# A change to a kernel

A Trainium2 kernel in raw Bass for eight cores. Each change is traced through the code before it is run; then its result is given, and at the end why.

## The inputs

From the reference program:

~~~python
kernel_name = 'mk_adaln_d2_jaxref_r8_97a993'
~~~

The reference program's inputs, by name, type and shape, before any split over the cores:

~~~text
L0_attn_seq: float32 [2, 1024, 128]
L0_attn_g_norm: float32 [128]
L0_attn_W_qkv: float32 [128, 3072]
L0_attn_W_out: float32 [1024, 128]
L0_attn_pm: float32 [2, 16, 16, 64]
L0_ffn_gate_w: float32 [64, 128]
L0_ffn_gate_bias: float32 [64]
L0_ffn_Wg: float32 [64, 88, 128]
L0_ffn_Wu: float32 [64, 88, 128]
L0_ffn_Wd: float32 [64, 128, 88]
L0_ffn_Sg: float32 [176, 128]
L0_ffn_Su: float32 [176, 128]
L0_ffn_Sd: float32 [128, 176]
L0_c: float32 [2, 128]
L0_wmod: float32 [128, 768]
L1_attn_norm_w: float32 [128]
L1_attn_op_w: float32 [128, 128]
L1_attn_op_b: float32 [128]
L1_attn_f_in_w: float32 [514, 64]
L1_attn_f_conv_w: float32 [384, 4]
L1_attn_f_conv_b: float32 [384]
L1_attn_f_dt_bias: float32 [2]
L1_attn_f_A_log: float32 [2]
L1_attn_f_D: float32 [2]
L1_attn_f_gnorm_w: float32 [128]
L1_attn_f_outp_w: float32 [64, 128]
L1_attn_b_in_w: float32 [514, 64]
L1_attn_b_conv_w: float32 [384, 4]
L1_attn_b_conv_b: float32 [384]
L1_attn_b_dt_bias: float32 [2]
L1_attn_b_A_log: float32 [2]
L1_attn_b_D: float32 [2]
L1_attn_b_gnorm_w: float32 [128]
L1_attn_b_outp_w: float32 [64, 128]
L1_ffn_w_router: float32 [128, 16]
L1_ffn_b_router: float32 [16]
L1_ffn_w1: float32 [512, 128]
L1_ffn_b1: float32 [512]
L1_ffn_w2: float32 [128, 512]
L1_ffn_b2: float32 [128]
L1_c: float32 [2, 128]
L1_wmod: float32 [128, 768]
~~~

## The kernel

This version passes the check below. Parts that the changes do not touch are left out, as marked.

~~~python
from contextlib import ExitStack
import numpy as np
import concourse.bass as bass
from concourse import mybir
F32 = mybir.dt.float32
F32R = mybir.dt.float32r
BF16 = mybir.dt.bfloat16
ALU = mybir.AluOpType
ACT = mybir.ActivationFunctionType
AX = mybir.AxisListType
P = 128
CORES, SPLIT_BATCH = 8, 2
BATCH, SEQ = 1, 1024
QUARTERS = CORES // SPLIT_BATCH
OWN = SEQ // QUARTERS
TOK = BATCH * SEQ
TILES = TOK // P
BLK = 256
MBLK = 512
BANK = 512
BLKS = TOK // BLK
HEADS, DH, SEG, PM = 16, 64, 64, 16
PAIRS = HEADS // 2
KEYS = SEG + PM
ITER = 256
ITERS = TOK // ITER
SEGS = ITER // SEG
QG = 4
UNITS = (ITER // P) * HEADS // QG
EXPERTS, FF, GROUPS, TOPG = 64, 88, 8, 4
GSIZE = EXPERTS // GROUPS
CHUNKS = EXPERTS * FF // P + 2
# ... lines 33 to 40 left out
    def sb(name, shape, dt=F32):
        return ctx.enter_context(nc.sbuf_tensor(prefix + name, shape, dt))
# ... lines 43 to 47 left out
    def sem(name):
        return ctx.enter_context(nc.semaphore(prefix + name))
# ... lines 50 to 52 left out
        _, _, sem = alloc(nc, ctx)
        s_x, s_pad = sem("g_x"), sem("g_pad")
# ... lines 55 to 72 left out
def stage_norm(nc, g, tag, layer, half, rms=None, residual=None, loads=(), splits=(), copies=()):
    norms = 2 if rms else 1
    scale, shift = (1, 0) if half == 0 else (4, 3)
    with ExitStack() as ctx:
        sb, ps, sem = alloc(nc, ctx)
        D, XN, SQ = (sb(tag + n, [P, TOK]) for n in ("D", "XN", "SQ"))
        ST, R = sb(tag + "ST", [P, norms, TILES]), sb(tag + "R", [P, norms, TILES])
        RH, RL = (sb(tag + n, [P, norms, TILES], F32R) for n in ("RH", "RL"))
        DH, DL = (sb(tag + n, [P, 2, BLK], F32R) for n in ("DH", "DL"))
        d_ps, ms_ps, r_ps = (ps.banks(tag + n, 2, BLK) for n in ("d_ps", "ms_ps", "r_ps"))
        s_cent, s_d, s_sq, s_ms, s_root, s_inv = (sem(tag + n) for n in ("cent", "d", "sq", "ms", "root", "inv"))
        s_r, s_ap, s_h = (sem(tag + n) for n in ("r", "ap", "h"))
# ... lines 85 to 88 left out
        TB = BLK // P
# ... lines 90 to 248 left out
def stage_attention(nc, d, g, a):
    with ExitStack() as ctx:
        sb, ps, sem = alloc(nc, ctx)
# ... lines 252 to 254 left out
        T = sb("T", [P, 2, 2, ITER])
        S = sb("S", [P, 2, 2, ITER])
        Q = sb("Q", [P, 2, PAIRS, ITER])
        K = sb("K", [P, 2, PAIRS, SEGS, KEYS])
        MX, NM = sb("MX", [P, 2, QG]), sb("NM", [P, 2, QG])
# ... lines 260 to 264 left out
        s_bank = ps("s_bank", [P, 2, 512])
        pt_bank = ps("pt_bank", [P, 2, QG, P])
        o_bank = ps("o_bank", [P, QG, P])
        qk_bank = ps("qk_bank", [P, 2, 2, ITER])
# ... lines 269 to 301 left out
        def _(pe):
# ... lines 303 to 362 left out
            def first():
# ... lines 364 to 403 left out
        def _(dve):
# ... lines 405 to 440 left out
            def first():
# ... lines 442 to 459 left out
        def _(pool):
# ... lines 461 to 477 left out
            def first():
# ... lines 479 to 490 left out
        def _(act):
            nc.scalar.preload_act_table(ACT.Exp)
            def exponent(it, u):
# ... lines 494 to 497 left out
                for j in range(QG):
                    ins = nc.scalar.activation(PR[:, u % 4, j, :], s_bank[:, u % 2, j * KEYS:(j + 1) * KEYS], ACT.Exp,
                                               scale=DH ** -0.5, bias=NM[:, u % 2, j:j + 1])
# ... lines 501 to 526 left out
            def first():
# ... lines 528 to 555 left out
    r.gate, r.gbias = sb("gate", [P, EXPERTS]), sb("gbias", [P, EXPERTS])
    return r, [(r.gate[:, :], d["gateT"]), (r.gbias[:, :], d["gbias"])]
RING, AHEAD, TBS = 4, 2, 2
# ... lines 559 to 564 left out
def stage_route(nc, d, g, r, e):
    with ExitStack() as ctx:
        sb, ps, sem = alloc(nc, ctx)
        gate, gbias = r.gate, r.gbias
# ... lines 569 to 572 left out
        M1, CNT, M2 = (sb(n, [P, TILES, GROUPS]) for n in ("M1", "CNT", "M2"))
# ... lines 574 to 576 left out
        WS, WR = sb("WS", [P, TILES]), sb("WR", [P, TILES])
# ... lines 578 to 648 left out
            def step(ins, wait=True):
                nonlocal n
                ins.then_inc(s_v, 1)
                n += 1
                if wait:
                    dve.wait_ge(s_v, n)
# ... lines 655 to 701 left out
def stage_experts(nc, d, g, e):
# ... lines 703 to 706 left out
    with ExitStack() as ctx:
        sb, ps, sem = alloc(nc, ctx)
        W, WH, WL = e.W, e.WH, e.WL
        zero = sb("zero", [P, MBLK], BF16)
        SG, TT = e.SG, sb("TT", [P, 2, MBLK])
# ... lines 712 to 716 left out
        s_g, s_u, s_silu, s_t = e.s_g, e.s_u, e.s_silu, e.s_t
        s_z, s_rb, s_hh, s_hi, s_lo, s_down, s_out = (
            sem("e_" + n) for n in ("z", "rb", "hh", "hi", "lo", "down", "out"))
        def runs(eng, body):
            for half in range(HALVES):
                n0 = half * CHUNKS
                def one(i, k):
# ... lines 724 to 854 left out
        sb, _, _ = alloc(nc, ctx)
        g.RT = sb("RT", [P, TOK], F32R)
        g.Hh, g.Hl = sb("Hh", [P, TOK], F32R), sb("Hl", [P, TOK], F32R)
        _, ps, sem = alloc(nc, ctx)
# ... lines 859 to 862 left out
        e.s_wh, e.s_wl, e.s_g, e.s_u, e.s_silu, e.s_t = (sem("e_" + n) for n in ("wh", "wl", "g", "u", "silu", "t"))
        e.SG, e.TP = sb("SG", [P, 2, MBLK]), sb("TP", [P, EARLY, MBLK])
# ... lines 865 to 891 left out
        sb, ps, sem = alloc(nc, ctx)
# ... lines 893 to 984 left out
            def step(ins):
                nonlocal n
                ins.then_inc(s_v, 1)
                n += 1
                dve.wait_ge(s_v, n)
# ... lines 990 to 1021 left out
def stage_mamba_scan(nc, g, m):
    SEQS, STEPS, SLOTS = DIRS * BATCH, SEQ // P, 4
    with ExitStack() as ctx:
        sb, ps, sem = alloc(nc, ctx)
# ... lines 1026 to 1035 left out
        d_ps = ps("dd_ps", [P, 2, 4, P])
        y_ps = ps("y_ps", [P, 2, 4, P])
        yt_ps = ps("yt_ps", [P, 2, 4, P])
        (s_z, s_cp, s_ar, s_t, s_d, s_ed, s_bt, s_gm, s_dx, s_ds, s_mt, s_y, s_y1, s_y2, s_h1, s_h2, s_yt, s_yev) = (
            sem("s_" + n) for n in ("z", "cp", "ar", "t", "d", "ed", "bt", "gm", "dx", "ds", "mt", "y", "y1", "y2", "h1",
                                    "h2", "yt", "yev"))
        block = ctx.enter_context(nc.Block())
        def early(U, n=2):
# ... lines 1044 to 1047 left out
        def at(i, q, n=P):
            return bass.ds(tile(i, q) * n, n)
        def units(eng, body, tail):
            def step(i):
                for q in range(SEQS):
                    body(i, q, i * SEQS + q)
# ... lines 1054 to 1194 left out
def stage_mamba_output(nc, g, m):
    with ExitStack() as ctx:
        sb, ps, sem = alloc(nc, ctx)
        wp, op = m.wp, m.op
        YG = sb("YG", [P, DIRS, TOK])
        SQ = sb("oSQ", [P, 2, BLK])
        CAT = sb("CAT", [P, 2, BLK])
        ms_ps, r_ps = ps.banks("oms", 2, BLK), ps.banks("or", 2, BLK)
        cat_ps, o_ps = ps.banks("cat_ps", 2, BLK), ps.banks("oo_ps", 2, BLK)
        s_dl = sem("o_dl")
        s_g1, s_g2, s_sq, s_ms, s_st, s_r, s_b, s_yn, s_cat, s_cc, s_o, s_out = (
            sem("o_" + n) for n in ("g1", "g2", "sq", "ms", "st", "r", "b", "yn", "cat", "cc", "o", "out"))
        ITEMS = DIRS * BLKS
        TB = BLK // P
        ST, R = sb("oST", [P, ITEMS, TB]), sb("oR", [P, ITEMS, TB])
        RH, RL = sb("oRH", [P, ITEMS, TB], F32R), sb("oRL", [P, ITEMS, TB], F32R)
        DH, DL = sb("oDH", [P, 2, TB, P], F32R), sb("oDL", [P, 2, TB, P], F32R)
# ... lines 1212 to 1253 left out
        def _(act):
# ... lines 1255 to 1260 left out
            def root(n):
# ... lines 1262 to 1272 left out
        def _(pool):
            def gate(n):
# ... lines 1275 to 1311 left out
                    nc.vector.scalar_tensor_tensor(out=g.Y[:, cols(n)], in0=o_ps[:, blk % 2, :], scalar=g.vec["op_b"],
                                                   in1=g.H[:, cols(n)], op0=ALU.add, op1=ALU.add).then_inc(s_out, 1)
# ... lines 1314 to 1316 left out
        sb, _, _ = alloc(nc, ctx)
# ... lines 1318 to 1328 left out
    f.w1, f.b1, f.w2 = sb("w1", [P, HID1]), sb("b1", [P, HID1 // P]), sb("w2", [P, HID1 // P, P])
# ... lines 1330 to 1333 left out
def stage_ffn(nc, g, f, out):
    CH = HID1 // P
    with ExitStack() as ctx:
        sb, ps, sem = alloc(nc, ctx)
        wr, br, b1, w2, sel, identb = f.wr, f.br, f.b1, f.w2, f.sel, f.identb
# ... lines 1339 to 1348 left out
        s_lg, s_v, s_exp, s_mt, s_mev, s_h, s_hr, s_mb, s_hm, s_y, s_yb, s_x, s_out = (
# ... lines 1350 to 1399 left out
        def _(act):
# ... lines 1401 to 1403 left out
            for J in range(JOBS):
# ... lines 1405 to 1408 left out
                nc.scalar.activation(HR[:, J % CH, cols(J // CH)], h_ps[:, J % 4, :], ACT.Relu,
                                     bias=b1[:, J % CH:J % CH + 1]).then_inc(s_hr, 1)
# ... lines 1411 to 1414 left out
            for b in range(BLKS):
                act.wait_ge(s_y, b + 1)
                nc.scalar.activation(g.Y[:, cols(b)], y_ps[:, b % 2, :], ACT.Identity, bias=g.vec["b2"]).then_inc(s_yb, 1)
        @block.vector
        def _(dve):
            n = 0
            def step(ins, wait=True):
                nonlocal n
                ins.then_inc(s_v, 1)
                n += 1
                if wait:
                    dve.wait_ge(s_v, n)
            for b in range(BLKS):
                dve.wait_ge(s_hr, b + 1)
                step(nc.vector.tensor_tensor(Hl[:, cols(b)], g.H[:, cols(b)], Hh[:, cols(b)], ALU.subtract), wait=False)
# ... lines 1430 to 1453 left out
            for b in range(BLKS):
                batch = b * BLK // SEQ
                dve.wait_ge(s_yb, b + 1)
                nc.vector.scalar_tensor_tensor(out=g.X[:, cols(b)], in0=g.Y[:, cols(b)],
                                               scalar=g.mod[:, 1, 5, batch:batch + 1], in1=g.X[:, cols(b)],
                                               op0=ALU.mult, op1=ALU.add).then_inc(s_x, 1)
            for q in range(QUARTERS):
                dve.wait_ge(s_x, BLKS + q)
                quarter = g.X[:, q * OWN:(q + 1) * OWN]
                if q == 0:
                    nc.vector.tensor_scalar(g.H[:, 0:OWN], quarter, g.mine[:, 0:1], None, ALU.mult).then_inc(s_x, 1)
                else:
                    nc.vector.scalar_tensor_tensor(out=g.H[:, 0:OWN], in0=quarter, scalar=g.mine[:, q:q + 1],
                                                   in1=g.H[:, 0:OWN], op0=ALU.mult, op1=ALU.add).then_inc(s_x, 1)
FFN_STEPS = BLKS + 11 + 2 * TILES
VECS = ("g_norm", "norm_w", "op_b", "b2", "gn_f", "gn_b", "D_f", "D_b")
def general_path(nc, d, g, out):
    with ExitStack() as ctx:
        sb, _, _ = alloc(nc, ctx)
        g.X, g.H = (sb(n, [P, TOK]) for n in ("X", "H"))
        g.Y = sb("Y", [P, max(TOK, 2 * HEADS * DH)])
        g.U = sb("U", [P, TOK + ITER])
# ... lines 1476 to 1485 left out
        with ExitStack() as scope:
            sb, _, sem = alloc(nc, scope)
            m, loads = mamba_loads(d, g, sb, sem)
            stage_norm(nc, g, "n2", 1, 0, rms=(g.vec["norm_w"], g.eps5), residual=(0, 5), loads=loads,
# ... lines 1490 to 1495 left out
HALO = 4
WIN = OWN + 2 * HALO
WT = 88
WTILES = WIN // WT
SPAN = SEG + OWN + HALO
ST0 = 108
SPAN_TILES = SPAN // ST0
HALO_KEYS = SEG + HALO
# ... lines 1504 to 1510 stand in the diff
        nc.tensor.matmul(bank, g.still[:, 0:P], g.still[:, 0:BANK], start=True, stop=True, skip_group_check=True)
def window_start(d, g, nc, w, a):
    n = SPAN
# ... lines 1514 to 1527 stand in the diff
        sp.dma_start(wmod[:, 0, 0:2 * P], d["wmod"][:, 0, 0:2 * P]).then_inc(a.s_shift_scale, 16)
        sp.dma_start(a.wqk[:, 0:4, :].rearrange("p a b -> p (a b)"), d["wqi"][:, 0:4 * P]).then_inc(a.s_first_items, 16)
        sp.dma_start(a.cs[:, :, :], d["cs_span"]).then_inc(a.s_cs, 16)
        sp.dma_start(g.vecs[:, :], d["vecs"]).then_inc(s_vec, 16)
# ... lines 1532 to 1543 left out
    def scalar_program(act):
        act.dma_start(ct[:, :, :], d["ct"]).then_inc(s_c, 16)
        act.dma_start(g.ident[:, :], d["ident"]).then_inc(s_id, 16)
        nc.scalar.preload_act_table(ACT.Silu)
        act.wait_ge(s_c, 16)
        nc.scalar.activation(st[:, :, :], ct[:, :, :], ACT.Silu).then_inc(s_silu, 1)
        nc.scalar.preload_act_table(ACT.Sqrt)
        act.wait_ge(s_d, 1)
# ... lines 1552 to 1578 stand in the diff
        fill(nc, g, fill_ps, START_FILL[0])
# ... lines 1580 to 1595 stand in the diff
    def vector_program(dve):
        nc.vector.memset(g.still[:, :], 0.0).then_inc(s_one, 1)
        nc.vector.memset(g.eps[:, 0:1], 1e-5)
        nc.vector.memset(g.eps[:, 1:2], float(np.finfo(np.float32).eps))
# ... lines 1600 to 1621 stand in the diff
    vector_program(nc.vector)
def window_attention_buffers(sb, ps, sem):
    a = Shared()
    a.sb, a.sem = sb, sem
# ... lines 1626 to 1632 left out
    a.s_bank = ps("s_bank", [P, 2, BANK])
    a.pt_bank = ps("pt_bank", [P, 2, QG * P])
    a.o_bank = ps("o_bank", [P, BANK])
    a.qk_bank = ps.banks("qk_bank", 2, SPAN)
    a.v_bank = ps("v_bank", [P, BANK])
    a.s_wmod = [sem(f"a_wmod{layer}") for layer in range(2)]
    a.s_shift_scale, a.s_first_items, a.s_items, a.s_cs, a.s_csk, a.s_pmk, a.s_wv, a.s_mask, a.s_pmv, a.s_wo, a.s_xr, a.s_u = (
        sem("a_" + n) for n in ("shift_scale", "first_items", "items", "cs", "csk", "pmk", "wv", "mask", "pmv", "wo", "xr", "u"))
    return a
def window_attention(nc, g, w, a, e, prefetch):
    STEPS, QUARTER, HALO_STEP, RING = 9, 4, 7, 3
    LATE = 6
    ITEMS = 4 * QUARTER
# ... lines 1646 to 1649 left out
    MOD_STEPS, MOD_PART = (4, 5), 4
    SLOT = P + 2 * HALO
    HK = HALO_KEYS + PM
    with ExitStack() as ctx:
        sb, _, sem = alloc(nc, ctx, "own_")
        TURNS = 4
        T, S = sb("T", [P, TURNS, SPAN]), sb("S", [P, TURNS, SPAN])
# ... lines 1657 to 1662 left out
        s_bank, pt_bank, o_bank, qk_bank, v_bank = a.s_bank, a.pt_bank, a.o_bank, a.qk_bank, a.v_bank
# ... lines 1664 to 1667 left out
        s_mod, s_gate, s_zero = sem("a_mod"), sem("a_gate"), sem("a_zero")
        y_ps = qk_bank[:, 1, 0:WIN]
        mod = g.mod[:, :, :, :].rearrange("p l v o -> p (l v o)")
# ... lines 1671 to 1711 left out
        def _(pe):
# ... lines 1713 to 1795 left out
            def modulation(part):
                if part:
                    pe.wait_ge(s_vev, evicted(len(V_PARTS)))
                for n in range(MOD_PART * part, MOD_PART * (part + 1)):
# ... lines 1800 to 1802 left out
                    to = mod_ps[0][:, n:n + 1] if part == 0 else mod_ps[1][:, n - MOD_PART:n - MOD_PART + 1]
# ... lines 1804 to 1952 left out
        def _(act):
# ... lines 1954 to 1980 left out
            nc.scalar.activation(K[:, :, :, SEG:KEYS], a.pmk[:, :, :].unsqueeze(2).broadcast_to([P, PAIRS, OWN // SEG, PM]), ACT.Copy,
                                 scale=-(DH ** -0.5)).then_inc(s_pm, 1)
# ... lines 1983 to 2029 left out
SHARED_CHUNKS = 2
# ... lines 2031 to 2040 left out
    loads, at = [], e.load_of.index(first)
# ... lines 2042 to 2046 left out
def window_moe_buffers(nc, d, sb, sem):
# ... lines 2048 to 2051 left out
    e.gate, e.gbias = sb("gate", [P, EXPERTS]), sb("gbias", [P, EXPERTS])
    e.s_w = [sem(f"e_w{k}") for k in range(len(EARLY_LOADS + LATE_LOADS))]
    e.s_small, e.s_wh, e.s_wl = sem("e_small"), sem("e_wh"), sem("e_wl")
    small = [(e.gate[:, :], d["gateT"], e.s_small), (e.gbias[:, :], d["gbias"], e.s_small), (e.sel[:, :], d["spread"], e.s_small)]
# ... lines 2056 to 2065 left out
def window_experts(nc, d, g, w, e, m, f):
    n, RING, T = WIN, DEPTH + 4, WT
    shape = [T, WTILES, EXPERTS]
    with ExitStack() as ctx:
        sb, ps, sem = alloc(nc, ctx, "own_")
        D, XN, SQ = (sb("w1" + k, [P, n]) for k in ("D", "XN", "SQ"))
        ST, R = sb("w1ST", [T, WTILES]), sb("w1R", [T, WTILES])
# ... lines 2073 to 2079 left out
        T8, WS, WR = sb("T8", [T, WTILES, 8]), sb("WS", [T, WTILES]), sb("WR", [T, WTILES])
        RT, RB = sb("RT", [EXPERTS, n]), sb("RB", [P, SPREADS, n])
        W_late = sb("W_late", [P, sum(LATE_LOADS), 3, P])
        SG, TP = sb("SG", [P, 3, n]), sb("TP", [P, RING, n])
# ... lines 2084 to 2090 left out
        d_ps, r_ps, ms_ps = g_ps[:, 0, :], u_ps[:, 0, :], u_ps[0:T, 2, 0:WTILES]
        s_d, s_sq, s_ms, s_root, s_inv, s_r, s_ap = (sem("w1" + k) for k in ("d", "sq", "ms", "root", "inv", "r", "ap"))
        s_hf, s_high, s_low = sem("r_hf"), sem("r_high"), sem("r_low")
        s_lg, s_sig, s_v, s_route, s_tr, s_rt, s_sp, s_rb = (sem("r_" + k) for k in ("lg", "sig", "v", "route", "tr", "rt", "sp", "rb"))
        s_g, s_u, s_uc, s_silu, s_t, s_hh, s_down = (sem("r_" + k) for k in ("g", "u", "uc", "silu", "t", "hh", "down"))
# ... lines 2096 to 2162 left out
            def step(ins, last=True):
                nonlocal done
                ins.then_inc(s_v, 1)
                done += 1
                if last:
                    dve.wait_ge(s_v, done)
# ... lines 2169 to 2235 left out
        def _(pe):
            def gate_up(c):
                pe.wait_ge(e.s_wl, c + 1)
                if c >= 3:
                    pe.wait_ge(s_silu, c if c in PACED else c - 2)
# ... lines 2241 to 2243 left out
                three_parts(nc, u_ps[:, c % 3, :], *parts(c, 1), Hh[:, :], Hl[:, :]).then_inc(s_u, 1)
# ... lines 2245 to 2262 left out
            nc.tensor.matmul(d_ps, g.center[:, :], w.X[:, :], start=True, stop=True).then_inc(s_d, 1)
            fill(nc, g, acc[:, :], FILL[1])
            pe.wait_ge(s_sq, 1)
            for t in range(WTILES):
                mm = nc.tensor.matmul(ms_ps[:, t:t + 1], SQ[:, t * T:(t + 1) * T], g.mean_col[:, :], start=True, stop=True)
            mm.then_inc(s_ms, 1)
            fill(nc, g, acc[:, :], FILL[1])
            pe.wait_ge(s_inv, 1)
# ... lines 2271 to 2273 left out
            mm.then_inc(s_r, 1)
# ... lines 2275 to 2290 left out
OWN_AT = slice(HALO, HALO + OWN)
OTILES = OWN // P
# ... lines 2293 to 2306 left out
def window_ffn_buffers(d, sb, sem):
    f = Shared()
    f.wr, f.br = sb("wr", [P, BLOCKS16]), sb("br", [P, BLOCKS16])
    f.w1, f.b1, f.w2 = sb("w1", [P, HID1]), sb("b1", [P, HID1 // P]), sb("w2", [P, HID1 // P, P])
    f.identb = sb("fidentb", [P, P], BF16)
    f.s_load = sem("f_load")
    pairs = [(f.wr[:, :], d["wr"]), (f.br[:, :], d["br"]), (f.w1[:, :], d["w1s"]), (f.b1[:, :], d["b1s"]),
# ... lines 2314 to 2320 stand in the diff
        W, T, WS, n, TS, CH = WIN, WT, WTILES, OWN, OTILES, HID1 // P
# ... lines 2322 to 2327 stand in the diff
        KEPT, BAD, F = sb("KEPT", shape), sb("BAD", [P, 1]), sb("F", [1, 2])
        XBC, SZ = sb("XBC", [P, DIRS, 3, n]), sb("SZ", [P, DIRS, n])
        BC, XZ, XZ2, YN = (sb(k, [P, DIRS, n]) for k in ("BC", "XZ", "XZ2", "YN"))
        half = sb("half", [P, 2])
        per = [P, DIRS, TS, 2]
        S, S2, WT2 = sb("S_tok", per), sb("S2_tok", per), sb("WT2", per)
        MS, OST, OR = (sb(k, [P, DIRS, TS]) for k in ("oMS", "oST", "oR"))
        XH, XF = sb("XH", [P, n]), sb("XF", [P, n])
        D3, XN3, SQ3 = (sb("w3" + k, [P, n]) for k in ("D", "XN", "SQ"))
        ST3, R3 = sb("w3ST", [P, TS]), sb("w3R", [P, TS])
        w1a, wra, b1s, brs, gb2 = sb("w1a", [P, HID1]), sb("wra", [P, BLOCKS16]), sb("b1s", [P, CH]), sb("brs", [P, BLOCKS16]), sb("gb2", [P, 1])
        routes = [P, TS, BLOCKS16]
        V, MX, SM, RC = sb("fV", routes), sb("fMX", [P, TS]), sb("fSM", [P, TS]), sb("fRC", [P, TS])
        PA, PR = (sb(k, [P, TS, BLOCKS16 + FTOP]) for k in ("PA", "fPR"))
        T8, MK = sb("fT8", [P, TS, 8]), sb("MK", [P, TS, P], BF16)
        HR = sb("HR", [P, CH, n])
# ... lines 2344 to 2364 stand in the diff
        s_d3, s_o, s_sq3, s_ms3, s_st3, s_r3, s_sp3, s_xn3, s_x3, s_wa = (
            sem("w3" + k) for k in ("d", "o", "sq", "ms", "st", "r", "sp", "xn", "x3", "wa"))
        s_lg, s_fv, s_l, s_exp, s_mk, s_hp, s_hr, s_mb, s_hm, s_y, s_x = (
# ... lines 2368 to 2370 left out
        shift, scale, gate = (g.mod[:, 1, k, 0:1] for k in range(3))
        shift3, scale3, gate3 = (g.mod[:, 1, k, 0:1] for k in range(3, 6))
        def flag(engine):
            return nc.values_load(g.general[0:1, 0:1], engines=[engine.engine], min_val=0, max_val=1)
        def job(J, dr):
            return bank[2 * (J % 3) + dr][:, 0:n]
# ... lines 2377 to 2382 left out
        def sync_program(sp):
            sp.wait_ge(s_general, 1)
            g.is_general["sync"] = flag(nc.sync)
            sp.wait_ge(s_x, 1)
# ... lines 2387 to 2394 left out
            nc.gpsimd.tensor_tensor(w1a[:, :], f.w1[:, :], scale3.broadcast_to([P, HID1]), ALU.mult).then_inc(s_wa, 1)
            pool.wait_ge(s_general, 1)
            g.is_general["gpsimd"] = flag(nc.gpsimd)
# ... lines 2398 to 2408 stand in the diff
                    pe.wait_ge(s_idm, 1)
                for t in range(WS):
                    mm = nc.tensor.matmul(r_ps[k][:, t * T:(t + 1) * T], R[:, k, t:t + 1].broadcast_to([T, P]),
                                          IDM[:, t, :] if k else g.ident[0:T, 0:T], start=True, stop=True)
                mm.then_inc(s_r, 1)
            pad(0)
            nc.tensor.matmul(d_ps, g.center[:, :], w.X[:, :], start=True, stop=True).then_inc(s_d, 1)
            for dr in range(DIRS):
# ... lines 2417 to 2435 stand in the diff
            mm.then_inc(s_dt, 1)
            for J, c in enumerate(JOBS):
                if J:
                    pe.wait_ge(s_job, J)
                if J == 2:
                    pe.wait_ge(s_zev, 2 * DIRS)
                if J == 3:
                    pe.wait_ge(s_ev, DIRS)
                if c == 3:
                    for dr in range(DIRS):
                        mm = nc.tensor.matmul(job(J, dr), m.wz[rows(dr), :], w.U[rows(dr), OWN_AT], start=True, stop=True)
# ... lines 2447 to 2454 left out
            for dr in range(DIRS):
                pe.wait_ge(s_bcp, dr + 1)
                for t in range(TS):
                    mm = nc.tensor.matmul(bc_ps[:, dr, t:t + 1], BC[:, dr, tile(t)], g.ones[:, 0:1], start=True, stop=True)
            mm.then_inc(s_bc, 1)
            pe.wait_ge(s_xh, 1)
# ... lines 2461 to 2503 left out
            pad(8)
            pe.wait_ge(s_mk, 1)
            pe.wait_ge(s_x3, 1)
            for t in range(TS):
# ... lines 2508 to 2512 left out
            for c in range(CH):
                pe.wait_ge(s_hm, c + 1)
                mm = nc.tensor.matmul(y_ps, f.w2[:, c, :], HR[:, c, :], start=(c == 0), stop=(c == CH - 1))
            mm.then_inc(s_y, 1)
        def scalar_program(act):
            act.wait_ge(s_d, 1)
            nc.scalar.activation(SQ[:, :], d_ps, ACT.Square).then_inc(s_sq, 1)
            act.wait_ge(s_zt, 1)
# ... lines 2521 to 2533 stand in the diff
            nc.scalar.activation(LN[:, :, :], W1[:, :, :], ACT.Ln).then_inc(s_act, 1)
            nc.scalar.preload_act_table(ACT.Silu)
            for J, c in enumerate(JOBS):
                act.wait_ge(s_job, J + 1)
                for dr in range(DIRS):
                    if c < 3:
                        nc.scalar.activation(XBC[:, dr, c, :], job(J, dr), ACT.Silu, bias=m.cb[:, dr, c:c + 1]).then_inc(s_ev, 1)
                    else:
                        nc.scalar.activation(SZ[:, dr, :], job(J, dr), ACT.Silu).then_inc(s_ev, 1)
            for dr in range(DIRS):
                act.wait_ge(s_xz, dr + 1)
                nc.scalar.activation(XZ2[:, dr, :], XZ[:, dr, :], ACT.Square).then_inc(s_y2q, 1)
            nc.scalar.preload_act_table(ACT.Sqrt)
            act.wait_ge(s_oms, 2)
            nc.scalar.activation(OST[:, :, :], MS[:, :, :], ACT.Sqrt, bias=g.eps5).then_inc(s_ost, 1)
            act.wait_ge(s_d3, 1)
            nc.scalar.activation(SQ3[:, :], d3_ps, ACT.Square).then_inc(s_sq3, 1)
            act.wait_ge(s_ms3, 1)
            nc.scalar.activation(ST3[:, :], ms3_ps, ACT.Sqrt, bias=g.eps5).then_inc(s_st3, 1)
# ... lines 2553 to 2555 left out
            for c in range(CH):
                act.wait_ge(s_hp, c + 1)
                nc.scalar.activation(HR[:, c, :], h_ps[c], ACT.Relu, bias=b1s[:, c:c + 1]).then_inc(s_hr, 1)
            act.wait_ge(s_general, 1)
            g.is_general["scalar"] = flag(nc.scalar)
        def vector_program(dve):
            done = 0
            def step(ins):
                nonlocal done
# ... lines 2565 to 2591 stand in the diff
            step(nc.vector.tensor_tensor(NV[:, :, :], NV[:, :, :], VV[:, :, :], ALU.min))
            dve.wait_ge(s_act, 2)
            step(nc.vector.tensor_scalar(W1[:, :, :], E[:, :, :], 1.0, None, ALU.add))
# ... lines 2595 to 2597 left out
            step(nc.vector.reciprocal(DD[:, :, :], DD[:, :, :]))
            dve.wait_ge(s_act, 3)
            step(nc.vector.tensor_tensor(LN[:, :, :], LN[:, :, :], IZ[:, :, :], ALU.add))
            step(nc.vector.tensor_tensor(LN[:, :, :], LN[:, :, :], E[:, :, :], ALU.mult))
# ... lines 2602 to 2609 stand in the diff
            for dr in range(DIRS):
                nc.vector.tensor_tensor(BC[:, dr, :], XBC[:, dr, 1, :], XBC[:, dr, 2, :], ALU.mult).then_inc(s_bcp, 1)
            for dr in range(DIRS):
# ... lines 2613 to 2625 left out
            step(nc.vector.reciprocal(OR[:, :, :], OST[:, :, :]))
# ... lines 2627 to 2643 left out
            nc.vector.reciprocal(R3[:, :], ST3[:, :]).then_inc(s_r3, 1)
# ... lines 2645 to 2647 left out
            dve.wait_ge(s_xh, 2)
# ... lines 2649 to 2672 left out
            nc.vector.tensor_scalar(MK[:, :, :].rearrange("p t (e r) -> p t e r", e=BLOCKS16),
                                    PR[:, :, 0:BLOCKS16].unsqueeze(3).broadcast_to([P, TS, BLOCKS16, P // BLOCKS16]), -1.0, None, ALU.is_equal).then_inc(s_mk, 1)
# ... lines 2675 to 2680 left out
            nc.vector.scalar_tensor_tensor(out=w.XO[:, :], in0=y_ps, scalar=gate3, in1=w.XO[:, :], op0=ALU.mult, op1=ALU.add).then_inc(s_x, 1)
# ... lines 2682 to 2690 left out
        sb, _, sem = alloc(nc, top, "own_")
        w = Shared()
        w.U = sb("wU", [P, SPAN])
        w.X, w.H = sb("wX", [P, WIN]), sb("wH", [P, WIN])
# ... lines 2695 to 2707 left out
        w.U = w.U[:, 0:WIN]
# ... lines 2709 to 2711 left out
        sb, _, sem = alloc(nc, ctx)
        g = Shared()
        g.mod, g.vecs = sb("mod", [P, 2, 6, BATCH]), sb("vecs", [P, len(VECS)])
        g.ident, g.center, g.ones = (sb(n, [P, P]) for n in ("ident", "center", "ones"))
        g.onesr = sb("onesr", [P, P], F32R)
        g.mean_col, g.eps = sb("mean_col", [P, 1]), sb("eps", [P, 2])
        g.eps5, g.eps_machine = g.eps[:, 0:1], g.eps[:, 1:2]
        g.vec = {n: g.vecs[:, i:i + 1] for i, n in enumerate(VECS)}
        g.first = sb("first", [P, 2])
# ... lines 2721 to 2724 left out
        for name, engine in (("tensor", nc.tensor), ("scalar", nc.scalar), ("vector", nc.vector), ("gpsimd", nc.gpsimd), ("sync", nc.sync)):
# ... lines 2726 to 2735 left out
def constants():
    def bits(a):
        return np.ascontiguousarray((np.ascontiguousarray(a, np.float32).view(np.uint32) >> 16).astype(np.uint16))
    inv = (1.0 / np.float32(10000.0) ** (np.arange(0, DH, 2, dtype=np.float32) / np.float32(DH))).astype(np.float32)
# ... lines 2740 to 2749 left out
    pm, before, behind = j >= SEG + HALO, (j >= 2 * HALO) | (j <= ends), (j >= HALO) & (j <= HALO + ends)
# ... lines 2751 to 2763 left out
def layouts(x, sel):
# ... lines 2765 to 2787 left out
    first = np.r_[CHUNKS - SHARED_CHUNKS:CHUNKS, 0:CHUNKS - SHARED_CHUNKS]
# ... lines 2789 to 2825 left out
    at = own - HALO + np.arange(WIN)
# ... lines 2827 to 2848 left out
~~~

## The check

Each version is built for the chip and then run in the instruction-level simulator with its race detector on. The run must end, and the outputs must be finite and agree with the reference within bounds. A version can fail by a data race, a semaphore race, a deadlock, NaN or inf, wrong values, a read of memory that it has not written, or a refusal by the build. The simulator fills memory that was never written with NaN and refuses most reads of bytes that still belong to an earlier tile.

## Change 1, to the kernel above

~~~diff
--- before.py
+++ after.py
@@ -1504,7 +1504,7 @@
 EDGE = 3
 CARRY_GONE = -200.0
 FILL = (1, 2, 2, 3)
-START_FILL = (7, 1, 6, 2, 2)
+START_FILL = (7, 2, 1, 1, 1)
 ATTN_FILL = (1, 1, 1, 1, 0, 0, 0, 0, 0, 3, 4)
 def fill(nc, g, bank, times):
     for _ in range(times):
@@ -1514,14 +1514,19 @@
     sb, sem = a.sb, a.sem
     ct = sb("ct", [P, 2, 1])
     wmod, st = a.wmod, a.st
-    D, XN, SQ, H = (sb("w0" + k, [P, n]) for k in ("D", "XN", "SQ", "H"))
+    D, XN, SQ = (sb("w0" + k, [P, n]) for k in ("D", "XN", "SQ"))
     ST, R = (sb("w0" + k, [ST0, 2, SPAN_TILES]) for k in ("ST", "R"))
-    d_ps, ms_ps, r_ps = a.s_bank[:, 0, 0:n], a.s_bank[0:ST0, 1, 0:SPAN_TILES], a.pt_bank[:, 0, 0:n]
+    CO, SG = sb("w0CO", [P, 3]), sb("w0SG", [P, 2])
+    M2, C0 = sb("w0M2", [ST0, SPAN_TILES]), sb("w0C0", [ST0, 1])
+    t3 = SPAN_TILES
+    d_ps, r_ps = a.s_bank[:, 0, 0:n], (a.pt_bank[:, 0, 0:n], a.pt_bank[:, 1, 0:n])
+    ms_ps = a.qk_bank[0:ST0, 0, 0:t3]
+    sq_ps, cr_ps, c_ps = (a.s_bank[0:ST0, 1, at:at + k] for at, k in ((0, t3), (t3, t3), (2 * t3, 1)))
     mp0, fill_ps = a.v_bank[:, 0:2], a.o_bank[:, :]
-    s_x, s_c, s_id, s_vec, s_silu, s_first, s_dve, s_one = (
-        sem("m_" + k) for k in ("x", "c", "id", "vec", "silu", "first", "dve", "one"))
-    s_d, s_sq, s_ms, s_root, s_inv, s_r, s_ap, s_h = (
-        sem("w0" + k) for k in ("d", "sq", "ms", "root", "inv", "r", "ap", "h"))
+    s_x, s_c, s_id, s_vec, s_silu, s_first, s_one = (
+        sem("m_" + k) for k in ("x", "c", "id", "vec", "silu", "first", "one"))
+    s_d, s_dc, s_sq, s_co, s_ms, s_mod, s_root, s_inv, s_m2, s_r, s_ap = (
+        sem("w0" + k) for k in ("d", "dc", "sq", "co", "ms", "mod", "root", "inv", "m2", "r", "ap"))
     def sync_program(sp):
         sp.dma_start(a.X0[:, :], d["x_span"]).then_inc(s_x, 16)
         sp.dma_start(g.center[:, :], d["center"]).then_inc(s_x, 16)
@@ -1552,27 +1557,21 @@
         nc.scalar.activation(SQ[:, :], d_ps, ACT.Square).then_inc(s_sq, 1)
         act.wait_ge(s_ms, 1)
         nc.scalar.activation(ST[:, 0, :], ms_ps, ACT.Sqrt, bias=g.eps5[0:ST0]).then_inc(s_root, 1)
-        act.wait_ge(s_dve, 1)
-        act.wait_ge(s_ap, 1)
-        nc.scalar.activation(H[:, :], XN[:, :], ACT.Identity, scale=g.first[:, 1:2], bias=g.first[:, 0:1]).then_inc(s_h, 1)
-        act.wait_ge(s_h, 1)
-        nc.scalar.activation(SQ[:, :], H[:, :], ACT.Square).then_inc(s_sq, 1)
-        act.wait_ge(s_ms, 2)
-        nc.scalar.activation(ST[:, 1, :], ms_ps, ACT.Sqrt, bias=g.eps_machine[0:ST0]).then_inc(s_root, 1)
+        act.wait_ge(s_m2, 4)
+        nc.scalar.activation(ST[:, 1, :], M2[:, :], ACT.Sqrt, bias=C0[:, :]).then_inc(s_root, 1)
         nc.scalar.preload_act_table(ACT.Exp)
         act.wait_ge(s_id, 16)
         nc.scalar.activation(g.onesr[:, :], g.ident[:, :], ACT.Identity, scale=0.0, bias=1.0)
     def tensor_program(pe):
-        def mean_squares(k):
-            pe.wait_ge(s_sq, k + 1)
+        def over_tokens(out, moving, column):
             for t in range(SPAN_TILES):
-                mm = nc.tensor.matmul(ms_ps[:, t:t + 1], SQ[:, t * ST0:(t + 1) * ST0], g.mean_col[:, :], start=True, stop=True)
-            mm.then_inc(s_ms, 1)
+                mm = nc.tensor.matmul(out[:, t:t + 1], moving[:, t * ST0:(t + 1) * ST0], column, start=True, stop=True)
+            return mm
         def over_features(k):
             pe.wait_ge(s_inv, k + 1)
             pe.wait_ge(s_id, 16)
             for t in range(SPAN_TILES):
-                mm = nc.tensor.matmul(r_ps[:, t * ST0:(t + 1) * ST0], R[:, k, t:t + 1].broadcast_to([ST0, P]), g.ident[0:ST0, 0:ST0],
+                mm = nc.tensor.matmul(r_ps[k][:, t * ST0:(t + 1) * ST0], R[:, k, t:t + 1].broadcast_to([ST0, P]), g.ident[0:ST0, 0:ST0],
                                       start=True, stop=True)
             mm.then_inc(s_r, 1)
         pe.wait_ge(s_one, 1)
@@ -1580,16 +1579,21 @@
         pe.wait_ge(s_x, 32)
         nc.tensor.matmul(d_ps, g.center[:, :], a.X0[:, :], start=True, stop=True).then_inc(s_d, 1)
         fill(nc, g, fill_ps, START_FILL[1])
-        pe.wait_ge(s_one, 2)
-        mean_squares(0)
         pe.wait_ge(s_silu, 1)
         pe.wait_ge(a.s_shift_scale, 16)
         for v in range(2):
             mm = nc.tensor.matmul(mp0[:, v:v + 1], wmod[:, 0, v * P:(v + 1) * P], st[:, 0, :], start=True, stop=True)
         mm.then_inc(s_first, 1)
+        pe.wait_ge(s_one, 2)
+        pe.wait_ge(s_sq, 1)
+        over_tokens(ms_ps, SQ, g.mean_col[:, :]).then_inc(s_ms, 1)
+        fill(nc, g, fill_ps, START_FILL[2])
+        pe.wait_ge(s_co, 2)
+        nc.tensor.matmul(c_ps, g.first[:, 0:1].broadcast_to([P, ST0]), CO[:, 2:3], start=True, stop=True)
+        over_tokens(sq_ps, SQ, CO[:, 0:1])
+        pe.wait_ge(s_dc, 1)
+        over_tokens(cr_ps, D, CO[:, 1:2]).then_inc(s_mod, 1)
         over_features(0)
-        fill(nc, g, fill_ps, START_FILL[2])
-        mean_squares(1)
         fill(nc, g, fill_ps, START_FILL[3])
         over_features(1)
         fill(nc, g, fill_ps, START_FILL[4])
@@ -1600,22 +1604,37 @@
         nc.vector.memset(g.mean_col[:, :], 1.0 / P)
         nc.vector.memset(g.ones[:, :], 1.0).then_inc(s_one, 1)
         dve.wait_ge(s_sq, 1)
-        nc.vector.tensor_copy(D[:, :], d_ps)
-        for k in range(2):
-            dve.wait_ge(s_root, k + 1)
-            nc.vector.reciprocal(R[:, k, :], ST[:, k, :]).then_inc(s_inv, 1)
-            if k == 0:
-                dve.wait_ge(s_first, 1)
-                nc.vector.tensor_copy(g.first[:, 0:1], mp0[:, 0:1])
-                nc.vector.tensor_scalar(g.first[:, 1:2], mp0[:, 1:2], 1.0, None, ALU.add).then_inc(s_dve, 1)
-            dve.wait_ge(s_r, k + 1)
-            if k == 0:
-                nc.vector.tensor_tensor(XN[:, :], D[:, :], r_ps, ALU.mult).then_inc(s_ap, 1)
-            else:
-                dve.wait_ge(s_vec, 16)
-                dve.wait_ge(s_h, 1)
-                nc.vector.scalar_tensor_tensor(out=w.U[:, :], in0=H[:, :], scalar=g.vec["g_norm"], in1=r_ps,
-                                               op0=ALU.mult, op1=ALU.mult).then_inc(a.s_u, 1)
+        nc.vector.tensor_copy(D[:, :], d_ps).then_inc(s_dc, 1)
+        shift, scale = g.first[:, 0:1], g.first[:, 1:2]
+        dve.wait_ge(s_first, 1)
+        nc.vector.tensor_scalar(scale, mp0[:, 1:2], 1.0, None, ALU.add)
+        nc.vector.tensor_copy(shift, mp0[:, 0:1])
+        nc.vector.tensor_scalar(CO[:, 2:3], mp0[:, 0:1], 1.0 / P, None, ALU.mult).then_inc(s_co, 1)
+        dve.wait_ge(s_co, 1)
+        nc.vector.scalar_tensor_tensor(out=CO[:, 0:1], in0=scale, scalar=1.0 / P, in1=scale, op0=ALU.mult, op1=ALU.mult)
+        nc.vector.scalar_tensor_tensor(out=CO[:, 1:2], in0=scale, scalar=2.0 / P, in1=shift, op0=ALU.mult, op1=ALU.mult).then_inc(s_co, 1)
+        dve.wait_ge(s_root, 1)
+        nc.vector.reciprocal(R[:, 0, :], ST[:, 0, :]).then_inc(s_inv, 1)
+        dve.wait_ge(s_vec, 16)
+        nc.vector.tensor_tensor(SG[:, 0:1], scale, g.vec["g_norm"], ALU.mult)
+        nc.vector.tensor_tensor(SG[:, 1:2], shift, g.vec["g_norm"], ALU.mult).then_inc(s_co, 1)
+        dve.wait_ge(s_mod, 1)
+        dve.wait_ge(s_inv, 1)
+        nc.vector.tensor_scalar(C0[:, :], c_ps, float(np.finfo(np.float32).eps), None, ALU.add).then_inc(s_m2, 1)
+        nc.vector.tensor_tensor(M2[:, :], R[:, 0, :], sq_ps, ALU.mult).then_inc(s_m2, 1)
+        dve.wait_ge(s_m2, 2)
+        nc.vector.tensor_tensor(M2[:, :], M2[:, :], cr_ps, ALU.add).then_inc(s_m2, 1)
+        dve.wait_ge(s_m2, 3)
+        nc.vector.tensor_tensor(M2[:, :], M2[:, :], R[:, 0, :], ALU.mult).then_inc(s_m2, 1)
+        dve.wait_ge(s_root, 2)
+        nc.vector.reciprocal(R[:, 1, :], ST[:, 1, :]).then_inc(s_inv, 1)
+        dve.wait_ge(s_r, 1)
+        dve.wait_ge(s_co, 3)
+        nc.vector.scalar_tensor_tensor(out=XN[:, :], in0=D[:, :], scalar=SG[:, 0:1], in1=r_ps[0], op0=ALU.mult, op1=ALU.mult).then_inc(s_ap, 1)
+        dve.wait_ge(s_ap, 1)
+        dve.wait_ge(s_r, 2)
+        nc.vector.scalar_tensor_tensor(out=w.U[:, :], in0=XN[:, :], scalar=SG[:, 1:2], in1=r_ps[1],
+                                       op0=ALU.add, op1=ALU.mult).then_inc(a.s_u, 1)
     sync_program(nc.sync)
     scalar_program(nc.scalar)
     tensor_program(nc.tensor)
@@ -2314,7 +2333,7 @@
              (f.w2[:, :, :], d["w2s"]), (f.identb[:, :], d["identb"])]
     f.loads = len(pairs)
     return f, [(dst, src, f.s_load) for dst, src in pairs]
-TAIL_FILL = (1, 1, 2, 1, 2, 4, 2, 2, 3)
+TAIL_FILL = (1, 1, 1, 2, 0, 0, 2, 2, 3)
 def window_tail(nc, g, w, m, f, out):
     with ExitStack() as ctx:
         sb, ps, sem = alloc(nc, ctx, "own_")
@@ -2322,6 +2341,7 @@
         shape = [P, TS, 4]
         D, XN, SQ = (sb("w2" + k, [P, W]) for k in ("D", "XN", "SQ"))
         ST, R, IDM = sb("w2ST", [T, 2, WS]), sb("w2R", [T, 2, WS]), sb("IDM", [T, WS, T])
+        CO, SG, M2, C0 = sb("w2CO", [P, 4]), sb("w2SG", [P, 4]), sb("w2M2", [T, WS]), sb("w2C0", [T, 1])
         ZTG, ZO, ZC = (sb(k, [P, DIRS, P]) for k in ("ZTG", "ZO", "ZC"))
         A = sb("A", [P, 4])
         VV, NV, E, W1, DD, IZ, LN, DT, AA = (sb(k, shape) for k in ("VV", "NV", "E", "W1", "DD", "IZ", "LN", "DT", "AA"))
@@ -2344,21 +2364,22 @@
         bank = [ps(f"tail{k}", [P, BANK]) for k in range(6)]
         small, spare = ps("tail_small", [P, BANK]), ps("tail_spare", [P, BANK])
         d_ps, r_ps = bank[0][:, 0:W], (bank[1][:, 0:W], bank[2][:, 0:W])
-        ms_ps = (small[0:T, 0:WS], small[0:T, WS:2 * WS])
+        sq_ps = small[0:T, 64:64 + 2 * WS].rearrange("p (t k) -> p t k", k=2)
+        cr_ps, c_ps = bank[5][0:T, 0:WS], bank[5][0:T, WS:WS + 1]
         zt_ps = (bank[3][:, 0:P], bank[4][:, 0:P])
         zz_ps = bank[5][:, :].rearrange("p (d k f) -> p d k f", d=DIRS, k=2)
         dt_ps = small[:, 8:8 + 4 * TS].rearrange("p (t k) -> p t k", k=4)
         bc_ps = bank[3][:, 16:16 + DIRS * TS].rearrange("p (d t) -> p d t", d=DIRS)
         y2_ps = small[:, 24:24 + 2 * DIRS * TS].rearrange("p (d t h) -> p d t h", d=DIRS, h=2)
         bad_ps, b1_ps, br_ps = small[0:1, 40:41], bank[5][:, 44:44 + CH], bank[5][:, 48:48 + BLOCKS16]
-        ms3_ps = small[:, 64:64 + TS]
+        ms3_ps = small[:, 80:80 + TS]
         w_ps, d3_ps, o_ps = (spare[:, 0:n], bank[4][:, 0:n]), bank[2][:, 0:n], bank[3][:, 0:n]
         r3_ps = bank[0][:, 0:n]
         lg_ps = bank[1][:, 0:TS * BLOCKS16].rearrange("p (t e) -> p t e", t=TS)
         y_ps, mask_ps = bank[1][:, 0:n], bank[3][:, 0:n]
         h_ps = (bank[4][:, 0:n], bank[5][:, 0:n], bank[2][:, 0:n], bank[0][:, 0:n])
-        s_d, s_sq, s_ms, s_root, s_inv, s_r, s_ap, s_h, s_u, s_idm, s_zt, s_ztg, s_zz, s_zev = (
-            sem("w2" + k) for k in ("d", "sq", "ms", "root", "inv", "r", "ap", "h", "u", "idm", "zt", "ztg", "zz", "zev"))
+        s_d, s_dc, s_sq, s_co, s_ms, s_mod, s_root, s_inv, s_m2, s_r, s_ap, s_u, s_idm, s_zt, s_ztg, s_zz, s_zev = (
+            sem("w2" + k) for k in ("d", "dc", "sq", "co", "ms", "mod", "root", "inv", "m2", "r", "ap", "u", "idm", "zt", "ztg", "zz", "zev"))
         s_dt, s_v, s_act, s_job, s_ev, s_half, s_xh, s_bcp, s_bc, s_xz, s_y2q, s_y2, s_more = (
             sem("p_" + k) for k in ("dt", "v", "act", "job", "ev", "half", "xh", "bcp", "bc", "xz", "y2q", "y2", "more"))
         s_oms, s_ost, s_wt, s_wb, s_yn, s_flag, s_bad = (sem("p_" + k) for k in ("oms", "ost", "wt", "wb", "yn", "flag", "bad"))
@@ -2398,11 +2419,6 @@
         def tensor_program(pe):
             def pad(k):
                 fill(nc, g, spare[:, :], TAIL_FILL[k])
-            def mean_squares(k):
-                pe.wait_ge(s_sq, k + 1)
-                for t in range(WS):
-                    mm = nc.tensor.matmul(ms_ps[k][:, t:t + 1], SQ[:, t * T:(t + 1) * T], g.mean_col[:, :], start=True, stop=True)
-                mm.then_inc(s_ms, 1)
             def over_features(k):
                 pe.wait_ge(s_inv, k + 1)
                 if k == 1:
@@ -2417,19 +2433,25 @@
                 mm = nc.tensor.matmul(zt_ps[dr], m.op[rows(dr), :], m.wp[rows(dr), :], start=True, stop=True)
             mm.then_inc(s_zt, 1)
             pad(1)
-            mean_squares(0)
+            pe.wait_ge(s_co, 2)
+            pe.wait_ge(s_sq, 1)
+            for t in range(WS):
+                mm = nc.tensor.matmul(sq_ps[:, t, :], SQ[:, t * T:(t + 1) * T], CO[:, 0:2], start=True, stop=True)
+            mm.then_inc(s_ms, 1)
+            nc.tensor.matmul(c_ps, shift.broadcast_to([P, T]), CO[:, 3:4], start=True, stop=True)
+            pe.wait_ge(s_dc, 1)
+            for t in range(WS):
+                mm = nc.tensor.matmul(cr_ps[:, t:t + 1], D[:, t * T:(t + 1) * T], CO[:, 2:3], start=True, stop=True)
+            mm.then_inc(s_mod, 1)
             pad(2)
             over_features(0)
+            pad(3)
+            over_features(1)
             pe.wait_ge(s_ztg, DIRS)
             for dr in range(DIRS):
                 for k, right in enumerate((g.ident, g.center)):
                     mm = nc.tensor.matmul(zz_ps[:, dr, k, :], ZTG[:, dr, :], right[:, :], start=True, stop=True)
             mm.then_inc(s_zz, 1)
-            pad(3)
-            mean_squares(1)
-            pad(4)
-            over_features(1)
-            pad(5)
             pe.wait_ge(s_u, 1)
             for t in range(TS):
                 mm = nc.tensor.matmul(dt_ps[:, t, :], w.U[:, HALO + t * P:HALO + (t + 1) * P], m.wdt[:, :], start=True, stop=True)
@@ -2521,13 +2543,15 @@
             for dr in range(DIRS):
                 nc.scalar.activation(ZTG[:, dr, :], zt_ps[dr], ACT.Identity, scale=gate).then_inc(s_ztg, 1)
             act.wait_ge(s_ms, 1)
-            nc.scalar.activation(ST[:, 0, :], ms_ps[0], ACT.Sqrt, bias=g.eps5[0:T]).then_inc(s_root, 1)
-            act.wait_ge(s_ap, 1)
-            nc.scalar.activation(SQ[:, :], XN[:, :], ACT.Square, scale=scale, bias=shift).then_inc(s_sq, 1)
-            act.wait_ge(s_ms, 2)
-            nc.scalar.activation(ST[:, 1, :], ms_ps[1], ACT.Sqrt, bias=g.eps5[0:T]).then_inc(s_root, 1)
+            nc.scalar.activation(ST[:, 0, :], sq_ps[:, :, 0], ACT.Sqrt, bias=g.eps5[0:T]).then_inc(s_root, 1)
+            act.wait_ge(s_m2, 4)
+            nc.scalar.activation(ST[:, 1, :], M2[:, :], ACT.Sqrt, bias=C0[:, :]).then_inc(s_root, 1)
             nc.scalar.preload_act_table(ACT.Exp)
             nc.scalar.activation(A[:, :], m.al[:, :], ACT.Exp).then_inc(s_act, 1)
+            act.wait_ge(s_zz, 1)
+            for dr, gain in enumerate((g.vec["gn_f"], g.vec["gn_b"])):
+                for k, to in enumerate((ZO, ZC)):
+                    nc.scalar.activation(to[:, dr, :], zz_ps[:, dr, k, :], ACT.Identity, scale=gain).then_inc(s_zev, 1)
             act.wait_ge(s_v, 3)
             nc.scalar.activation(E[:, :, :], NV[:, :, :], ACT.Exp).then_inc(s_act, 1)
             act.wait_ge(s_v, 4)
@@ -2565,27 +2589,40 @@
                 ins.then_inc(s_v, 1)
                 done += 1
                 dve.wait_ge(s_v, done)
+            nc.vector.memset(CO[:, 0:1], 1.0 / P)
+            nc.vector.scalar_tensor_tensor(out=CO[:, 1:2], in0=scale, scalar=1.0 / P, in1=scale, op0=ALU.mult, op1=ALU.mult)
+            nc.vector.scalar_tensor_tensor(out=CO[:, 2:3], in0=scale, scalar=2.0 / P, in1=shift, op0=ALU.mult, op1=ALU.mult)
+            nc.vector.tensor_scalar(CO[:, 3:4], shift, 1.0 / P, None, ALU.mult).then_inc(s_co, 2)
+            nc.vector.tensor_tensor(SG[:, 0:1], scale, g.vec["norm_w"], ALU.mult)
+            nc.vector.tensor_tensor(SG[:, 1:2], shift, g.vec["norm_w"], ALU.mult)
+            nc.vector.tensor_tensor(SG[:, 2:3], scale, gate, ALU.mult)
+            nc.vector.tensor_scalar(SG[:, 3:4], shift, g.vec["op_b"], gate, ALU.add, ALU.mult)
+            nc.vector.tensor_tensor(gb2[:, :], g.vec["b2"], gate3, ALU.mult).then_inc(s_co, 1)
+            dve.wait_ge(s_sq, 1)
+            nc.vector.tensor_copy(D[:, :], d_ps).then_inc(s_dc, 1)
             nc.vector.tensor_tensor(IDM[:, :, :], g.ident[0:T, 0:T].unsqueeze(1).broadcast_to([T, WS, T]),
                                     m.exists[:, :].unsqueeze(2).broadcast_to([T, WS, T]), ALU.mult).then_inc(s_idm, 1)
-            nc.vector.tensor_tensor(gb2[:, :], g.vec["b2"], gate3, ALU.mult)
-            dve.wait_ge(s_sq, 1)
-            nc.vector.tensor_copy(D[:, :], d_ps)
             dve.wait_ge(s_root, 1)
             nc.vector.reciprocal(R[:, 0, :], ST[:, 0, :]).then_inc(s_inv, 1)
-            dve.wait_ge(s_r, 1)
-            nc.vector.tensor_tensor(XN[:, :], D[:, :], r_ps[0], ALU.mult).then_inc(s_ap, 1)
-            dve.wait_ge(s_ap, 1)
-            nc.vector.tensor_scalar(w.H[:, :], XN[:, :], scale, shift, ALU.mult, ALU.add).then_inc(s_h, 1)
-            dve.wait_ge(s_zz, 1)
-            for dr, gain in enumerate((g.vec["gn_f"], g.vec["gn_b"])):
-                for k, to in enumerate((ZO, ZC)):
-                    nc.vector.tensor_scalar(to[:, dr, :], zz_ps[:, dr, k, :], gain, None, ALU.mult).then_inc(s_zev, 1)
+            dve.wait_ge(s_mod, 1)
+            dve.wait_ge(s_inv, 1)
+            nc.vector.tensor_scalar(C0[:, :], c_ps, 1e-5, None, ALU.add).then_inc(s_m2, 1)
+            nc.vector.tensor_tensor(M2[:, :], R[:, 0, :], sq_ps[:, :, 1], ALU.mult).then_inc(s_m2, 1)
+            dve.wait_ge(s_m2, 2)
+            nc.vector.tensor_tensor(M2[:, :], M2[:, :], cr_ps, ALU.add).then_inc(s_m2, 1)
+            dve.wait_ge(s_m2, 3)
+            nc.vector.tensor_tensor(M2[:, :], M2[:, :], R[:, 0, :], ALU.mult).then_inc(s_m2, 1)
             dve.wait_ge(s_root, 2)
             nc.vector.reciprocal(R[:, 1, :], ST[:, 1, :]).then_inc(s_inv, 1)
-            dve.wait_ge(s_h, 1)
+            dve.wait_ge(s_r, 1)
+            dve.wait_ge(s_co, 3)
+            nc.vector.scalar_tensor_tensor(out=XN[:, :], in0=D[:, :], scalar=SG[:, 0:1], in1=r_ps[0], op0=ALU.mult, op1=ALU.mult).then_inc(s_ap, 1)
+            nc.vector.scalar_tensor_tensor(out=XH[:, :], in0=D[:, OWN_AT], scalar=SG[:, 2:3], in1=r_ps[0][:, OWN_AT],
+                                           op0=ALU.mult, op1=ALU.mult).then_inc(s_ap, 1)
+            dve.wait_ge(s_ap, 1)
             dve.wait_ge(s_r, 2)
-            nc.vector.scalar_tensor_tensor(out=w.U, in0=w.H[:, :], scalar=g.vec["norm_w"], in1=r_ps[1],
-                                           op0=ALU.mult, op1=ALU.mult).then_inc(s_u, 1)
+            nc.vector.scalar_tensor_tensor(out=w.U, in0=XN[:, :], scalar=SG[:, 1:2], in1=r_ps[1],
+                                           op0=ALU.add, op1=ALU.mult).then_inc(s_u, 1)
             dve.wait_ge(s_dt, 1)
             step(nc.vector.tensor_tensor(VV[:, :, :], dt_ps, m.dtb[:, :].unsqueeze(1).broadcast_to(shape), ALU.add))
             step(nc.vector.tensor_scalar(NV[:, :, :], VV[:, :, :], -1.0, None, ALU.mult))
@@ -2602,8 +2639,9 @@
             step(nc.vector.tensor_tensor(LN[:, :, :], LN[:, :, :], DD[:, :, :], ALU.mult))
             step(nc.vector.scalar_tensor_tensor(out=DT[:, :, :], in0=VV[:, :, :], scalar=0.0, in1=LN[:, :, :],
                                                 op0=ALU.max, op1=ALU.add))
-            step(nc.vector.tensor_scalar(XH[:, :], w.H[:, OWN_AT], g.vec["op_b"], gate, ALU.add, ALU.mult))
-            nc.vector.tensor_tensor(XH[:, :], XH[:, :], w.X[:, OWN_AT], ALU.add).then_inc(s_xh, 1)
+            dve.wait_ge(s_ap, 2)
+            nc.vector.scalar_tensor_tensor(out=XH[:, :], in0=XH[:, :], scalar=SG[:, 3:4], in1=w.X[:, OWN_AT],
+                                           op0=ALU.add, op1=ALU.add).then_inc(s_xh, 1)
             dve.wait_ge(s_xh, 1)
             nc.vector.tensor_scalar(XF[:, :], XH[:, :], gb2[:, :], None, ALU.add).then_inc(s_xh, 1)
             dve.wait_ge(s_ev, 2 * DIRS)
~~~

### Trace

1. Hunks in order.
- `START_FILL`: filler counts only.
- `window_start` allocations: `H` goes. `CO`, `SG`, `M2`, `C0` come. `r_ps` becomes two `pt_bank` banks, `ms_ps` moves to `qk_bank` bank 0, and `sq_ps`, `cr_ps`, `c_ps` sit in `s_bank` bank 1. Semaphores `dve`, `h` go; `dc`, `co`, `mod`, `m2` come.
- Start scalar: the second norm's root comes from `M2` with bias `C0`.
- Start tensor: `over_tokens`, a new order, `over_features` on `r_ps[k]`.
- Start vector: coefficients, the `M2` chain, a fused output.
- `TAIL_FILL`: counts. Tail allocations: `CO`, `SG`, `M2`, `C0`, `sq_ps` at `small` 64, `cr_ps`/`c_ps` in `bank[5]`, `ms3_ps` to 80, semaphores `dc`, `co`, `mod`, `m2` for `h`.
- Tail tensor: mean squares merged, `zz` moved behind `over_features(1)`.
- Tail scalar: the same root form; takes over the four `ZO`/`ZC` evictions.
- Tail vector: coefficients, `M2` chain, `XH` from `D`, `s_co` raised by 2 once.
- Last hunk: `XH` finished after `s_ap` 2.

2. Start algebra. H was D·r0·scale + shift. Its mean square is r0²·mean(D²scale²) + 2·r0·mean(D·scale·shift) + mean(shift²). `CO[:, 0:1]` is scale²/P, `CO[:, 1:2]` is 2·scale·shift/P, and `CO[:, 2:3]` is shift/P. `M2` goes R·sq, + cr, ·R; `C0` is c + machine eps. The root therefore has the old argument. Output: (D·scale·g·r0 + shift·g)·r1, equal to the old H·g·r1. Does an all-zero token break it? Then M2 is 0 and C0 is at least eps, so the root stays positive.

3. Start shapes. SPAN = 64+256+4 = 324, which is 3 tiles of 108. `sq_ps` is columns 0:3, `cr_ps` 3:6, `c_ps` 6:7 of one bank, rows 0:108. `c_ps` takes stationary [128,108] and moving [128,1], giving [108,1]. Each matmul is its own group with `start=True`, so the bits that a later one clears hurt nothing: no group accumulates across instructions. The last trip t=2 reads columns 216:324, inside `SQ` and `D`.

4. Start semaphores by hand. Vector: `s_sq` 1, copy D raises `s_dc` 1, waits `s_first` 1. PE raises `s_first` after silu and the weight load, neither of which needs the vector queue. Vector writes scale, shift, `CO[:, 2:3]`, with `s_co` 1 on the last. Are scale and shift complete when `dve.wait_ge(s_co, 1)` passes? The queue is strict FIFO and the marked instruction follows both, and the wait stands before the readers. `s_co` 2 then covers CO columns 0 and 1. PE needs `s_ms` work first (`s_one` 2, `s_sq` 1), then `s_co` 2, `s_dc` 1, and raises `s_mod` 1 before it waits on `s_inv` 1. Vector gets `s_root` 1 from the `s_ms` root and raises `s_inv` 1, then passes `s_mod`. `s_m2` runs 1 (C0), 2, 3, 4; scalar waits for 4, raises `s_root` 2, vector raises `s_inv` 2, PE raises `s_r` 2. There is no cycle.

5. Same-engine reads: `M2 + cr` follows `wait_ge(s_m2, 2)`, `M2·R` follows 3, `R[:, 0, :]` follows `wait_ge(s_inv, 1)`, SG follows `s_co` 3, XN follows `s_ap` 1. Each has its wait. Every vector instruction has at most one PSUM tensor input. SBUF inputs all start at partition 0, so the quadrant hazard is absent.

6. Start banks: do two engines meet in one bank? Scalar reads `qk_bank` 0 while PE writes `s_bank` 1: distinct. Vector reads `d_ps` in `s_bank` 0 after `s_sq` 1, behind the scalar read. Vector reads `s_bank` 1 after `s_mod`, with PE by then in `pt_bank` or `o_bank`. `r_ps[0]` may be read while PE writes `r_ps[1]`, hence the two banks. PE goes past `over_features(1)` only after `s_inv` 2, so `qk_bank` 0 and `s_bank` 1 have been read by then. `pt_bank` 1 is read until `a.s_u`; attention's earliest writes and `mod_ps` are in left-out lines, so nothing is drawn from them.

7. Tail algebra. `scale` was applied there without adding one before, so the same operand is right. U = (D·scale·norm_w·r0 + shift·norm_w)·r1 matches. XH = D·scale·gate·r0 + (shift+op_b)·gate + X matches (H+op_b)·gate + X. The existence mask enters only through `IDM` for k=1, and XH uses `r_ps[0]`, as H did. The two pointer scalars in `SG[:, 3:4]` are both fp32.

8. Tail shapes. WIN is 264, T 88, WS 3. `sq_ps` is columns 64:70, `ms3_ps` 80:82, `dt_ps` 8:16, `y2_ps` 24:32, `bad_ps` 40: disjoint. `sq_ps[:, t, :]` is [88,2] from moving `CO[:, 0:2]`. Column 0 is 1/P, giving the plain mean square; column 1 gives the weighted one.

9. Does `small` see scalar and vector together? Scalar reads `sq_ps[:, :, 0]` after `s_ms` 1 and raises `s_root` 1; vector waits `s_root` 1 before it reads `sq_ps[:, :, 1]`. Ordered. PE's next write there, `dt_ps`, stands behind `s_u`. `bank[5]`: vector reads c and cr before `s_inv` 2, and PE writes `zz_ps` only after `over_features(1)` has waited for that value.

10. Moved eviction. Scalar waits `s_zz` 1 after its second root. PE reaches `zz` after `s_inv` 2, which needs that root, and `s_ztg`, raised earlier by scalar. No loop back. Scalar then raises `s_zev` to 4. PE jobs J=0, 1 use banks 0 to 3, and J=2, which takes 4 and 5, waits `s_zev` 2·DIRS = 4. The exp waits `s_v` 3, which depends on `s_dt` and `s_u`, not on `s_zev`. Identity is filler in every table set.

11. Release of `bank[1]` and `bank[2]`: XN, XH and U all precede `s_u` on the vector queue, and PE waits `s_u` before any job. XH in place follows `s_ap` 2; XF follows `s_xh` 1.

12. Tail `s_co`: can an increment of 2 be met early? The single instruction `CO[:, 3:4]` moves 0 to 2, with columns 0, 1 and 2 ahead of it in FIFO. PE's wait for 2 is met only by it. `gb2` makes 3, read by the vector wait for SG. The value is unusual: the Trainium skill overview says compute semaphores step by 1. The page does not say that the builder refuses a larger immediate, so a residual build risk remains.

13. Removed names: `s_dve`, `s_h`, `ms_ps` pairs and `mean_squares` have no printed use left. `TAIL_FILL` zeros stand at indices 4 and 5, whose `pad(4)` and `pad(5)` are removed; index 8 still exists. Space shrinks in the start, since `H` was 1296 bytes, and grows by tens of bytes in the tail. Semaphores grow by 2 and 3; the total cannot be formed.

14. Forecast: a pass. The riskiest new access is `zz_ps` over `cr_ps` in `bank[5]`, closed by `pe.wait_ge(s_inv, k + 1)` with k=1. What remains is the `then_inc(s_co, 2)` form and unseen users of `pt_bank` bank 1 before `a.s_u`.

Verdict before the run: it passes the check (chance of passing: 82 in 100).

### Result

The version passed the check. It also gave the right result on a Trainium2 chip.

## Why change 1 passed

A near version failed with a data race:

~~~text
PsumBankConflict: PSUM bank conflict (core 0): Activation READ(own_s_bank) and the earlier PE WRITE(own_s_bank) both use PSUM bank 1, partitions 0-31, and nothing orders them: the earlier instruction is PE instruction #23 and engine Activation is only synchronized with PE instructions through #15.
Prior Instruction I-114 :  PE Matmult out=[dt.float32@own_s_bank_set+520:[[1024, 108], [1, 1]]] in=[dt.float32@own_w0CO_set+1:[[3, 128], [1, 1]], dt.float32@own_w0D_set+216:[[324, 128], [1, 108]]] start_tensor_calc=True stop_tensor_calc=True tile_size=(128, 128) tile_position=(0, 0)  update:S[own_w0mod]++1
[cut]
~~~

From that version to this one:

~~~diff
--- before.py
+++ after.py
@@ -1521,5 +1521,6 @@
     t3 = SPAN_TILES
     d_ps, r_ps = a.s_bank[:, 0, 0:n], (a.pt_bank[:, 0, 0:n], a.pt_bank[:, 1, 0:n])
-    ms_ps, sq_ps, cr_ps, c_ps = (a.s_bank[0:ST0, 1, at:at + k] for at, k in ((0, t3), (t3, t3), (2 * t3, t3), (3 * t3, 1)))
+    ms_ps = a.qk_bank[0:ST0, 0, 0:t3]
+    sq_ps, cr_ps, c_ps = (a.s_bank[0:ST0, 1, at:at + k] for at, k in ((0, t3), (t3, t3), (2 * t3, 1)))
     mp0, fill_ps = a.v_bank[:, 0:2], a.o_bank[:, :]
     s_x, s_c, s_id, s_vec, s_silu, s_first, s_one = (
@@ -2365,5 +2366,5 @@
         d_ps, r_ps = bank[0][:, 0:W], (bank[1][:, 0:W], bank[2][:, 0:W])
         sq_ps = small[0:T, 64:64 + 2 * WS].rearrange("p (t k) -> p t k", k=2)
-        cr_ps, c_ps = small[0:T, 72:72 + WS], small[0:T, 76:77]
+        cr_ps, c_ps = bank[5][0:T, 0:WS], bank[5][0:T, WS:WS + 1]
         zt_ps = (bank[3][:, 0:P], bank[4][:, 0:P])
         zz_ps = bank[5][:, :].rearrange("p (d k f) -> p d k f", d=DIRS, k=2)
~~~

The easiest place to break is the scalar read `nc.scalar.activation(ST[:, 0, :], ms_ps, ACT.Sqrt, ...)` in `window_start`. It waits for `s_ms` 1. PE goes straight on to `c_ps`, `sq_ps` and `cr_ps`, held only by `s_co` 2 and `s_dc` 1, and neither depends on `s_root`. Nothing orders that read against those writes, so only the bank separates them: `ms_ps = a.qk_bank[0:ST0, 0, 0:t3]`, with the writes in `s_bank` bank 1.

In the near version all four lay in that bank. The named write at +520 is 512 + 6 + 2, the last `cr_ps` column, with `w0D` at +216. From #15 to #23 are eight PE instructions: one fill, one `c_ps`, three `sq_ps`, three `cr_ps`. Counted from the first fill, 7 fills, `d_ps`, 2 fills, two `mp0` matmuls and three `ms_ps` matmuls make 15, so #15 is the matmul that raises `s_ms`. The reader is that Sqrt: the only other scalar read of `s_bank` in `window_start`, the Square of `d_ps`, waits for #8 and reads bank 0 of the pair.

The tail had the same shape in `small`, where PE wrote `cr_ps` and `c_ps` while scalar could read `sq_ps`. They now lie in `bank[5]`, and the later `zz_ps` waits for `s_inv` 2. The message stops before the tail, so that half alone was not run.

The rule, from the PSUM page and the message: two engines may not use one bank and quadrant unordered, even at different columns.

The trace in hindsight. The forecast was right. Step 6 decided it: "Scalar reads `qk_bank` 0 while PE writes `s_bank` 1: distinct"; steps 8 and 9 cover the tail. Recounted: SPAN 324, three tiles of 108, WS 3, `H` 1296 bytes, semaphores 16 to 18 and 14 to 17. Step 2 tried only an all-zero token, not cancellation between the `sq` and `cr` terms. The result settles step 12's doubt about `then_inc(s_co, 2)` for the build, and the doubt of steps 6 and 14 about left-out users of `pt_bank` for the checker. The chip run gave the right result too.

To carry over. When a reordered chain lets PE write more small results while another engine reads an earlier one, check by PSUM bank and not by column, and find the wait that orders the pair or the bank that separates them.
